# A change to a kernel

A Trainium2 kernel in raw Bass. Each change is traced through the code before it is run; then its result is given, and at the end why.

## The inputs

The reference program's inputs, by name, type and shape:

~~~text
L0_attn_query: float32 [1, 1024, 256]
L0_attn_kv_k: float32 [32, 128, 256]
L0_attn_kv_v: float32 [32, 128, 256]
L0_attn_Wq: float32 [256, 256]
L0_attn_Wo: float32 [256, 256]
L0_ffn_router_w: float32 [8, 256]
L0_ffn_w1: float32 [8, 256, 64]
L0_ffn_w2: float32 [8, 64, 256]
L0_ffn_w3: float32 [8, 256, 64]
L0_c: float32 [1, 256]
L0_wmod: float32 [256, 1536]
L1_attn_key: float32 [2, 256, 256]
L1_attn_value: float32 [2, 256, 256]
L1_attn_Wqkv: float32 [768, 256]
L1_attn_Wproj: float32 [256, 256]
L1_attn_bproj: float32 [256]
L1_ffn_ln1_w: float32 [256]
L1_ffn_ln2_w: float32 [256]
L1_ffn_wq: float32 [256, 2048]
L1_ffn_wk: float32 [256, 2048]
L1_ffn_wv: float32 [256, 2048]
L1_ffn_wo: float32 [2048, 256]
L1_ffn_gate_w: float32 [16, 256]
L1_ffn_eg_w: float32 [16, 176, 256]
L1_ffn_eu_w: float32 [16, 176, 256]
L1_ffn_ed_w: float32 [16, 256, 176]
L1_ffn_sg_w: float32 [352, 256]
L1_ffn_su_w: float32 [352, 256]
L1_ffn_sd_w: float32 [256, 352]
L1_c: float32 [1, 256]
L1_wmod: float32 [256, 1536]
~~~

## The kernel

This version passes the check below. Parts that the changes do not touch are left out, as marked.

~~~python
from contextlib import ExitStack
import numpy as np
import concourse.bass as bass
from concourse import mybir
F32 = mybir.dt.float32
BF16 = mybir.dt.bfloat16
F32R = mybir.dt.float32r
ALU = mybir.AluOpType
ACT = mybir.ActivationFunctionType
AX = mybir.AxisListType
P = 128
T = 1024
# ... lines 13 to 15 left out
H = 16
HD = 16
QH = 512
# ... lines 19 to 23 left out
class Room:
    def __init__(self, nc, ctx, tag, cleared):
        self.nc, self.ctx, self.tag, self.cleared, self.sems = nc, ctx, tag, cleared, []
        ctx.callback(self.end)
    def end(self):
# ... lines 29 to 32 left out
        self.cleared[:] = [self.nc.alloc_semaphore(name=f"{self.tag}_held{n}", num=n) for n in numbers]
    def sb(self, name, shape, dt=F32):
        return self.ctx.enter_context(self.nc.sbuf_tensor(f"{self.tag}_{name}", shape, dt))
    def sem(self, name):
        self.sems.append(self.nc.alloc_semaphore(name=f"{self.tag}_{name}"))
        return self.sems[-1]
    def block(self):
        return self.ctx.enter_context(self.nc.Block())
CLEARED = []
def send_rows(eng, strips, rows, sources, h, per_strip, loaded):
    at = HD * (h % 8)
    for n in strips:
        cols = slice(0, T) if per_strip is None else slice(n * per_strip, (n + 1) * per_strip)
        for m, src in enumerate(sources):
            row = STRIP * n + HD * m
            eng.dma_start(rows[row:row + HD, :].bitcast(F32), src[at:at + HD, h // 8, cols].bitcast(F32)).then_inc(loaded, 16)
DIRECT = (H - 2, H - 1)
class Merge:
    PARTS = ((0, 8, 0), (8, DIRECT[0], 1))
    PIECES = ((0, 8), (8, 12), (12, DIRECT[0]))
    STEPS = 20
    PAIRS = 12
    def __init__(self, room, psum, ident, o_dram, den_dram, o_stored, o_full, o_out, s1_free, chunks, o, w_dram, gate, x, bias_dram=None):
        self.psum, self.ident, self.o_dram, self.den_dram, self.w_dram = psum, ident, o_dram, den_dram, w_dram
        self.o_stored, self.o_full, self.o_out, self.s1_free, self.chunks = o_stored, o_full, o_out, s1_free, chunks
        self.o, self.gate, self.x, self.bias_dram = o, gate, x, bias_dram
        sb, sem = room.sb, room.sem
        self.o4 = sb("o4", [P, DC, 4, T])
        self.w = sb("w", [P, DC, D])
        self.w_direct = sb("w_direct", [P, 2, D + 1])
        self.den4 = sb("den4", [P, 2, 4, P])
        self.den = sb("den", [P, 2, P])
        self.rec = sb("rec", [P, 2, P])
        self.rec_wide = sb("rec_wide", [P, T])
        self.rec_token = sb("rec_token", [P, self.STEPS])
        self.bias = sb("bias", [P, D]) if bias_dram is not None else None
        parts = range(len(self.PARTS))
        self.den_loaded, self.sums_loaded, self.den_steps, self.sum_steps = (
            [sem(f"{n}{i}") for i in parts] for n in ("den_loaded", "sums_loaded", "den_steps", "sum_steps"))
        self.rec_ready, self.rec_stored, self.wide_loaded, self.o_ready = (
            [sem(f"{n}{i}") for i in parts] for n in ("rec_ready", "rec_stored", "wide_loaded", "o_ready"))
        self.w_clear, self.w_loaded, self.w_gated, self.sel_ready = sem("w_clear"), sem("w_loaded"), sem("w_gated"), sem("sel_ready")
        self.out_full, self.out_free, self.token_ready = sem("out_full"), sem("out_free"), sem("token_ready")
        self.bias_loaded, self.bias_scaled, self.bias_done = (
            (sem(n) for n in ("bias_loaded", "bias_scaled", "bias_done")) if bias_dram is not None else (None, None, None))
    def rows(self, n):
        lo, hi, c = self.PARTS[n]
        return slice(0, HD * (hi - lo))
    def den_rows(self, n):
        lo, hi, c = self.PARTS[n]
        return slice(0, 8 * (hi - lo))
    def place(self, lo, hi):
        n = 0 if lo < self.PARTS[0][1] else 1
        first = self.PARTS[n][0]
        return n, self.PARTS[n][2], slice(HD * (lo - first), HD * (hi - first)), slice(8 * (lo - first), 8 * (hi - first))
    def piece_dram(self, lo, hi):
        return self.o_dram[lo:hi, :, :].rearrange("h p t -> (h p t)").rearrange("(p h t) -> p h t", p=P, t=T)
    def load_weights(self, sp):
        for lo, hi in self.PIECES + ((DIRECT[0], H),):
            n, c, rows, den_rows = self.place(lo, hi)
            sp.dma_start(self.w[rows, c, :], self.w_dram[HD * lo:HD * hi, :].rearrange("(h d) n -> d h n", d=HD)).then_inc(self.w_loaded, 16)
        if self.bias is not None:
            sp.dma_start(self.bias[:, :], self.bias_dram.broadcast_to([P, D])).then_inc(self.bias_loaded, 16)
    def store(self, sp, u):
        h, half = u // 2, u % 2
        lo, hi = next(piece for piece in self.PIECES if piece[0] <= h < piece[1])
        sp.dma_start(self.piece_dram(lo, hi)[:, h - lo, half * QH:(half + 1) * QH], self.o_out[:, half, :]).then_inc(self.o_stored[half], 16)
    def load_direct(self, sp, g):
        if g == 0:
            sp.wait_ge(self.w_clear, 1)
        sp.dma_start(self.w_direct[32 * g:32 * g + HD, :, 0:D],
                     self.w_dram[HD * DIRECT[0]:HD * H, :].rearrange("(h d) n -> d h n", d=HD)).then_inc(self.w_loaded, 16)
    def store_reciprocals(self, sp, n):
        lo, hi, c = self.PARTS[n]
        sp.wait_ge(self.rec_ready[n], 1)
        sp.dma_start(self.den_dram[lo:hi, :].rearrange("h (c n) -> (h c) n", n=P), self.rec[self.den_rows(n), n, :]).then_inc(self.rec_stored[n], 16)
    def widen(self, sp, n):
# ... lines 110 to 112 left out
        for lo, hi in self.PIECES:
            if self.place(lo, hi)[0] == n:
                rows = self.place(lo, hi)[2]
                sp.dma_start(self.rec_wide[rows, :], self.den_dram[lo:hi, :].unsqueeze(0).broadcast_to([HD, hi - lo, T])).then_inc(self.wide_loaded[n], 16)
    def load_den(self, sp, lo, hi):
        n, c, rows, den_rows = self.place(lo, hi)
        for stored in self.o_stored:
# ... lines 120 to 122 left out
    def load_sums(self, sp, lo, hi, strips):
        n, c, rows, den_rows = self.place(lo, hi)
        for stored in self.o_stored:
# ... lines 126 to 154 left out
    def gate_weights(self, pool):
        gate = self.gate.unsqueeze(1).broadcast_to([P, 2, D])
        pool.wait_ge(self.w_loaded, 128)
        pool.tensor_tensor(self.w[:, :, :], self.w[:, :, :], gate, ALU.mult).then_inc(self.w_gated, 1)
        pool.tensor_tensor(self.w_direct[:, :, 0:D], self.w_direct[:, :, 0:D], gate, ALU.mult).then_inc(self.w_gated, 1)
        pool.wait_ge(self.w_gated, 2)
    def scale_bias(self, pool):
        pool.wait_ge(self.bias_loaded, 16)
        pool.tensor_tensor(self.bias[:, :], self.bias[:, :], self.gate, ALU.mult).then_inc(self.bias_scaled, 1)
# ... lines 164 to 168 left out
    def select(self, dve):
        by_strip = self.ident[:, :].rearrange("p (g r) -> p r g", r=32)
# ... lines 171 to 180 left out
    def add_out(self, dve, k):
        bank = k % 4
        dve.wait_ge(self.out_full, k + 1)
        if k == 0 and self.bias is not None:
# ... lines 185 to 198 left out
    def product(self, pe, k):
        bank = k % 4
        if k == 0:
            pe.wait_ge(self.s1_free, self.chunks)
            pe.wait_ge(self.w_gated, 2)
            pe.wait_ge(self.sel_ready, 2)
        if k >= 4:
            pe.wait_ge(self.out_free, k - 3)
        if self.is_pair(k):
            i = k - self.PAIRS
            if i == 0:
                for ready in self.o_ready:
                    pe.wait_ge(ready, 1)
            deep = self.rows(1)
            for a in range(2):
                token, out = slice((2 * i + a) * P, (2 * i + a + 1) * P), self.psum[:, bank, a * D:(a + 1) * D]
                pe.matmul(out, self.o[:, 0, token], self.w[:, 0, :], start=(a == 0), stop=False)
                mm = pe.matmul(out, self.o[deep, 1, token], self.w[deep, 1, :], start=False, stop=(a == 1))
            mm.then_inc(self.out_full, 1)
            return
        t, n = self.tile_of(k), int(k >= 8)
        pe.wait_ge(self.o_full, 2 * DIRECT[n] + t // 4 + 1)
        pe.matmul(self.psum[:, bank, 0:D + 1], self.o_out[:, 2 * n + t // 4, (t % 4) * P:(t % 4 + 1) * P], self.w_direct[:, n, :],
                  start=True, stop=True).then_inc(self.out_full, 1)
class Attention:
    def __init__(self, nc, ctx, psum, ident, ident_bf, tag, nkt, nb, o_dram, k_dram=None, v_dram=None, v_sb=None):
        self.nc, self.psum, self.ident, self.ident_bf, self.nkt, self.nb = nc, psum, ident, ident_bf, nkt, nb
        self.k_dram, self.v_dram, self.v_sb, self.o_dram = k_dram, v_dram, v_sb, o_dram
        self.per_strip = nkt * P // 2
        self.steps = nkt // 2
        self.shift = 6
        self.turn_at = nkt - 6
        self.nch = nkt * P // 1024
        self.ring = 3
        self.group = 4
        self.pring = 2 * self.group
        self.groups = nkt // self.group
        self.us = 2 * H
        self.chunks = self.us * self.steps
        self.early = 2
        self.room = room = Room(nc, ctx, tag, CLEARED)
        sb, sem = room.sb, room.sem
        if k_dram is not None:
            self.k_in = sb("k_in", [P, self.per_strip], F32)
            self.v_in = sb("v_in", [P, nkt * HD], F32)
        self.k_rows = sb("k_rows", [P, nb, self.per_strip], F32R)
        self.q_rows = sb("q_rows", [P, nb, T], F32R)
        self.v_ext = sb("v_ext", [P, nb, nkt, 32], F32)
        self.probs = sb("probs", [P, self.pring, QH], F32)
        self.o_out = sb("o_out", [P, 4, QH], F32)
# ... lines 249 to 254 left out
        self.q_max = sb("q_max", [P, 2, QH], F32R)
# ... lines 256 to 260 left out
        self.q_loaded = [sem(f"q_loaded{b}") for b in range(nb)]
        self.v_loaded = sem("v_loaded")
        self.v_ready = sem("v_ready")
        self.zeros_ready = sem("zeros_ready")
        self.table_loaded = sem("table_loaded")
        self.v_const = sem("v_const")
        self.s1_full = sem("s1_full")
        self.s1_free = sem("s1_free")
        self.neg_ready = sem("neg_ready")
        self.max_steps = sem("max_steps")
        self.max_ready = sem("max_ready")
        self.turned = sem("turned")
        self.row_ready = sem("row_ready")
        self.q_set = sem("q_set")
        self.turn_const = sem("turn_const")
        self.s2_full = sem("s2_full")
        self.exp_done = sem("exp_done")
        self.pv_done = sem("pv_done")
        self.o_full = sem("o_full")
        self.o_stored = [sem(f"o_stored{b}") for b in range(2)]
    def merging(self, den_dram, o, w_dram, gate, x, bias_dram=None):
        return Merge(self.room, self.psum, self.ident, self.o_dram, den_dram, self.o_stored, self.o_full, self.o_out,
                     self.s1_free, self.chunks, o, w_dram, gate, x, bias_dram)
    def out_buffer(self, u):
        return u - 2 * DIRECT[0] if u >= 2 * DIRECT[0] else u % 2
    def steps_after(self, u, g):
        if self.groups >= 8:
            s = (u - 2 * DIRECT[1]) * self.groups + g - 6
            if 0 <= s < 6:
                return range(2 * s, 2 * s + 2)
            return range(s + 6, s + 7) if 6 <= s < 10 else range(0)
        s = (u - 2 * DIRECT[1]) * self.groups + g + 1
        return range(2 * s, 2 * s + 2) if 0 <= s < 5 else range(0)
    def filling(self, j):
        return j + (j >= self.turn_at)
    def bank_of(self, n):
        return 4 + n % self.ring
    def strip_of(self, j, rows):
        return slice(STRIP * (j % 2), STRIP * (j % 2) + rows)
    def load_k(self, sp, h):
        keys = self.k_dram[HD * h:HD * h + HD, :]
# ... lines 302 to 308 left out
    def split_keys(self, pool, h):
        b = h % self.nb
        pool.wait_ge(self.k_loaded, 96 * (h + 1))
        pool.tensor_tensor(self.k_rows[:, b, :], self.k_in[:, :], self.zeros[:, 0:1].broadcast_to([P, self.per_strip]),
                           ALU.add).then_inc(self.k_high, 1)
        pool.wait_ge(self.k_high, h + 1)
        for s in range(2):
            low = slice(STRIP * s + LOW_K, STRIP * s + MROW)
            pool.tensor_tensor(self.k_rows[low, b, :], self.k_in[low, :], self.k_rows[low, b, :],
                               ALU.subtract).then_inc(self.k_split, 1)
        pool.wait_ge(self.k_split, 2 * h + 2)
    def copy_v(self, pool, h):
        b = h % self.nb
        if self.v_sb is None:
            pool.wait_ge(self.v_loaded, 16 * (h + 1))
            v = self.v_in[:, :].rearrange("p (k d) -> p k d", d=HD)
        else:
            v = self.v_sb[:, h, :, :]
        if h >= self.nb:
            pool.wait_ge(self.o_full, 2 * (h - self.nb + 1))
        z = self.zeros[:, :].rearrange("p (k d) -> p k d", d=HD)
        pool.tensor_tensor(self.v_ext[:, b, :, 0:HD], v, z, ALU.add).then_inc(self.v_ready, 1)
    def clear_queries(self, pool):
        pool.memset(self.q_rows[:, :, :].bitcast(F32), 0.0).then_inc(self.q_set, 1)
    def clear(self, pool):
        pool.memset(self.max_bf[:, :, :, :, :], 0.0).then_inc(self.turn_const, 1)
        pool.memset(self.v_ext[:, :, :, :], 0.0).then_inc(self.v_const, 1)
        pool.wait_ge(self.v_const, 1)
        pool.memset(self.v_ext[:, :, :, HD:HD + 1], 1.0).then_inc(self.v_const, 1)
    def first_keys(self, pool):
        pool.memset(self.k_in[:, :], 1.0).then_inc(self.k_set, 1)
        pool.wait_ge(self.k_set, 1)
        pool.memset(self.zeros[:, :], 0.0).then_inc(self.zeros_ready, 1)
        pool.wait_ge(self.zeros_ready, 1)
        self.clear_queries(pool)
        self.clear(pool)
        self.split_keys(pool, 0)
# ... lines 346 to 352 left out
    def run(self, block, load_q, load_kr, q_loads, merge, projection, front=None):
        psum, nkt, nb, steps, groups, group, us = self.psum, self.nkt, self.nb, self.steps, self.groups, self.group, self.us
        q_rows, k_rows = self.q_rows, self.k_rows
        ahead = steps + self.shift
        raw = self.v_sb is None
        first_heads = min(nb, 3)
        in_slots = sum(len(self.steps_after(u, g)) for u in range(us) for g in range(groups))
        def heads_split(u):
            return min(H, self.early + u + 1, nb + u // 2)
        @block.sync
        def _(sp):
            sp.wait_ge(self.q_set, 1)
            projection.queries_done(sp)
            for h in range(first_heads):
                strips = (0,) if h == 0 else (0, 1)
                load_q(sp, strips, q_rows[:, h, :], h, self.q_loaded[h])
                if not raw:
                    if h == 0:
                        sp.wait_ge(self.k_set, 1)
                        projection.chunk_done(sp, 0)
                    load_kr(sp, strips, k_rows[:, h, :], h, self.q_loaded[h])
                if raw and h == 0:
                    sp.wait_ge(self.k_split, 2)
                    self.load_k(sp, 1)
            got = first_heads
            if raw:
                sp.wait_ge(self.v_ready, 1)
                self.load_v(sp, 1)
                for h in range(2, self.early + 1):
                    sp.wait_ge(self.k_split, 2 * h)
                    self.load_k(sp, h)
                    sp.wait_ge(self.v_ready, h)
                    self.load_v(sp, h)
            sent = self.early + 1 if raw else H
            for u in range(2 * DIRECT[0]):
                sp.wait_ge(self.o_full, u + 1)
                merge.store(sp, u)
                if got < min(H, nb + (u + 1) // 2):
                    if got == 8:
                        projection.chunk_done(sp, 1)
                    load_q(sp, (0, 1), q_rows[:, got % nb, :], got, self.q_loaded[got % nb])
                    if not raw:
                        load_kr(sp, (0, 1), k_rows[:, got % nb, :], got, self.q_loaded[got % nb])
                    got += 1
                while sent < min(H, heads_split(u) + 1):
                    sp.wait_ge(self.k_split, 2 * sent)
                    self.load_k(sp, sent)
                    sp.wait_ge(self.v_ready, sent)
                    self.load_v(sp, sent)
                    sent += 1
                if u == 2:
                    merge.load_weights(sp)
# ... lines 405 to 421 left out
            if front is not None:
                sp.wait_ge(front.extra_loaded, 16)
        @block.gpsimd
        def _(pool):
            def split_max(u):
# ... lines 427 to 432 left out
                rest = self.max_rest[:, :].unsqueeze(2).broadcast_to([P, 4, 2])
# ... lines 434 to 438 left out
                pool.tensor_tensor(bf[:, :, :, MROW + 1], rest, zero, ALU.add).then_inc(self.max_steps, 1)
                pool.wait_ge(self.max_steps, u * 3 + 3)
                pool.tensor_tensor(bf[:, :, :, MROW + 2], rest, bf[:, :, :, MROW + 1], ALU.subtract).then_inc(self.max_ready, 1)
# ... lines 442 to 446 left out
            if raw:
# ... lines 448 to 458 left out
            for u in range(us):
                if u + 1 < us:
                    split_max(u + 1)
                for h in range(done, heads_split(u)):
                    self.copy_v(pool, h)
                    if raw:
                        self.split_keys(pool, h)
                done = heads_split(u)
                if u == 3 and front is not None:
                    front.make_gates(pool, merge.rec_wide)
                if u == 6 and merge.bias is not None:
                    merge.scale_bias(pool)
                if u in (8, 9) and merge.bias is not None:
# ... lines 472 to 485 left out
        def _(pe):
            def first_wait(n):
                u, c = n // steps, n % steps
                if n >= 2:
                    pe.wait_ge(self.s1_free, n - 1)
                if c == 0 and u % 2 == 0:
                    h = u // 2
                    pe.wait_ge(self.q_loaded[h % nb], 16 * q_loads * (h // nb + 1))
                    if raw:
                        pe.wait_ge(self.k_split, 2 * h + 2)
            def first_half(n, s):
                u, c = n // steps, n % steps
                b, half, qt, ch = (u // 2) % nb, u % 2, c // self.nch, c % self.nch
                q0, k0 = half * QH + qt * P, ch * 512
# ... lines 500 to 502 left out
            def bank_free(u, n):
# ... lines 504 to 507 left out
                if n - self.ring == self.turn_at:
                    if u + 1 < us:
# ... lines 510 to 513 left out
            def turn_maxima(u):
                b, half, bank = (u // 2) % nb, u % 2, self.bank_of(self.turn_at)
                bank_free(u - 1, self.turn_at)
                if u == 0:
                    pe.wait_ge(self.turn_const, 2)
                pe.matmul(psum[0:QMAX_ROWS, bank, :], self.ident_r[0:STRIP + MROW, 0:QMAX_ROWS],
                          q_rows[0:STRIP + MROW, b, half * QH:(half + 1) * QH], start=True, stop=False)
                pe.wait_ge(self.max_ready, u + 1)
                for t in range(4):
                    parts = self.max_bf[:, u % 2, t, :, :].rearrange("p s r -> p (s r)")
                    mm = pe.matmul(psum[0:QMAX_ROWS, bank, t * P:(t + 1) * P], parts[:, 0:QMAX_ROWS], self.ident_bf[:, :], start=False, stop=(t == 3))
                mm.then_inc(self.turned, 1)
            def pv_group(u, n):
                b = (u // 2) % nb
                pe.wait_ge(self.exp_done, u * nkt + group * (n + 1))
                if n == 0:
                    if u > 0:
                        pe.wait_ge(self.o_full, u)
                    pe.wait_ge(self.v_ready, u // 2 + 1)
                for j in range(group * n, group * (n + 1)):
                    g, block_at = j % 4, (j % 2) * (nkt // 2) + j // 2
                    mm = pe.matmul(psum[32 * g:32 * g + 32, 7, :], self.v_ext[:, b, block_at, :], self.probs[:, j % self.pring, :],
                                   start=(j < 4), stop=(j >= nkt - 4))
                mm.then_inc(self.pv_done, 1)
            def second_wait(u, j):
                bank_free(u, self.filling(j))
                if j == 0:
                    pe.wait_ge(self.row_ready, u + 1)
            def second_chunk(u, j):
                b, k0, rows = (u // 2) % nb, (j // 2) * P, self.strip_of(j, SROWS)
                pe.matmul(psum[:, self.bank_of(self.filling(j)), :], k_rows[rows, b, k0:k0 + P],
                          self.q_max[rows, u % 2, :], start=True, stop=True).then_inc(self.s2_full, 1)
            def slot(u, g):
                j = group * g
                one = u * steps + 2 * g + ahead
# ... lines 549 to 551 left out
                if one < self.chunks:
# ... lines 553 to 557 left out
                if j + 2 == self.turn_at and u + 1 < us:
                    turn_maxima(u + 1)
                if two < self.chunks:
# ... lines 561 to 572 left out
                elif u > 0:
                    pv_group(u - 1, groups - 1)
# ... lines 575 to 577 left out
            if front is not None:
# ... lines 579 to 582 left out
            for n in range(ahead):
# ... lines 584 to 588 left out
                if front is not None:
                    front.later_products(pe, n)
            projection.banks_free(pe)
            if front is not None:
# ... lines 593 to 596 left out
            for u in range(us):
                for g in range(groups):
                    slot(u, g)
            pv_group(us - 1, groups - 1)
            for k in range(in_slots, merge.STEPS):
                merge.product(pe, k)
        @block.vector
        def _(dve):
            def first_pass_chunk(n):
                u, c = n // steps, n % steps
                dve.wait_ge(self.s1_full, n + 1)
                dve.tensor_reduce(self.max_part[:, u % 2, c // self.nch, c % self.nch:c % self.nch + 1],
                                  psum[:, 2 * (n % 2):2 * (n % 2) + 2, :], AX.XY, ALU.max).then_inc(self.s1_free, 1)
                if c == steps - 1:
                    dve.wait_ge(self.s1_free, n + 1)
                    if u >= 2:
                        dve.wait_ge(self.max_ready, u - 1)
# ... lines 614 to 619 stand in the diff
                    dve.wait_ge(self.o_stored[half], 16 * (u // 2))
                dve.tensor_copy(self.o_out[:, self.out_buffer(u), :], psum[:, 7, :]).then_inc(self.o_full, 1)
            dve.tensor_copy(self.ident_r[:, :], self.ident[:, :]).then_inc(self.turn_const, 1)
            merge.select(dve)
            projection.low_parts(dve)
            for n in range(ahead):
                first_pass_chunk(n)
            for u in range(us):
                for s in range(steps):
                    if s == 2 and u > 0:
                        take_sums(u - 1)
                        if u == 2 * DIRECT[1]:
                            merge.reciprocals(dve, 1)
                    n = u * steps + s + ahead
                    if n < self.chunks:
                        first_pass_chunk(n)
                    if s % 2 == 1:
                        for k in self.steps_after(u, s // 2):
                            merge.add_out(dve, k)
                if u == 20:
                    merge.reciprocals(dve, 0)
            take_sums(us - 1)
# ... lines 642 to 645 left out
        def _(act):
            def put_row(u):
                act.wait_ge(self.turned, u + 1)
                act.activation(self.q_max[0:QMAX_ROWS, u % 2, :], psum[0:QMAX_ROWS, self.bank_of(self.turn_at), :],
                               ACT.Copy).then_inc(self.row_ready, 1)
# ... lines 651 to 653 left out
            if not raw:
                load_table()
            projection.high_queries(act)
            projection.queries_done(act)
            act.wait_ge(self.q_set, 1)
            load_q(act, (1,), q_rows[:, 0, :], 0, self.q_loaded[0])
            if not raw:
                projection.high_keys(act)
                projection.chunk_done(act, 0)
                act.wait_ge(self.k_set, 1)
                load_kr(act, (1,), k_rows[:, 0, :], 0, self.q_loaded[0])
            projection.high_parts(act, 1)
            if raw:
                load_table()
            projection.values(act)
            if front is not None:
# ... lines 670 to 678 stand in the diff
                    if p >= self.pring and p % group == 0:
# ... lines 680 to 685 stand in the diff
    COLS = ((0, 0), (0, 1), (0, 3), (0, 4), (1, 0), (1, 1))
    ROWS = ((0, 2), (0, 5), (1, 2), (1, 5), (1, 3), (1, 4))
    ROW_BANKS = (4, 5, 7)
    COL_BANK = 6
    def __init__(self, room, psum, space, ident, ident_bf, mod_col, mod_row, gates, x, h_t, wq):
        self.psum, self.ident, self.ident_bf, self.mod_col, self.mod_row, self.gates = psum, ident, ident_bf, mod_col, mod_row, gates
        self.x, self.h_t, self.wq = x, h_t, wq
        space = space[:, :, :, :].rearrange("p c g t -> p (c g t)")
        self.wmod = space[:, 0:24 * D].rearrange("p (l c n) -> p l c n", l=2, c=DC)
        self.xn = space[:, 24 * D:(24 + TT) * D].rearrange("p (t n) -> p t n", n=D)
        sb, sem = room.sb, room.sem
        self.c = sb("c", [P, 2 * DC])
        self.c_exp = sb("c_exp", [P, 2 * DC])
        self.c_silu = sb("c_silu", [P, 2 * DC])
        self.c_wide = sb("c_wide", [P, 2 * DC, P])
        self.ones = sb("ones", [P, P])
        self.ones_bf = sb("ones_bf", [P, P], BF16)
        self.root = sb("root", [P, 1])
        self.stats = sb("stats", [P, TT, 6])
        self.mv = sb("mv", [P, TT, 2])
        self.var = sb("var", [P, TT])
        self.rstd = sb("rstd", [P, TT])
        self.shift = sb("shift", [P, TT])
        self.c_loaded, self.id_loaded, self.extra_loaded, self.wq_loaded = (sem(n) for n in ("c_loaded", "id_loaded", "extra_loaded", "wq_loaded"))
        self.x_loaded = [sem(f"x_loaded{i}") for i in range(2)]
        self.w_loaded = [sem(f"w_loaded{i}") for i in range(3)]
        self.exp_ready, self.silu_steps, self.ones_ready, self.wide_ready = (sem(n) for n in ("exp_ready", "silu_steps", "ones_ready", "wide_ready"))
        self.root_table, self.id_cast = sem("root_table"), sem("id_cast")
        self.cols_full, self.cols_taken, self.later_full, self.later_taken = (sem(n) for n in ("cols_full", "cols_taken", "later_full", "later_taken"))
        self.steps, self.var_ready, self.std_ready, self.rstd_ready = (sem(n) for n in ("steps", "var_ready", "std_ready", "rstd_ready"))
        self.even_ready, self.odd_ready, self.turned_x, self.h_taken = (sem(n) for n in ("even_ready", "odd_ready", "turned_x", "h_taken"))
        self.gate_steps = sem("gate_steps")
        groups = [("col", i, c) for i in range(2, len(self.COLS)) for c in range(DC)] + [("row", i, 0) for i in range(len(self.ROWS))]
        self.groups = sorted(groups, key=lambda g: (self.COLS if g[0] == "col" else self.ROWS)[g[1]][0])
        self.first_chunk = 2
    def register(self, block, attention, c_dram, wmod_dram, ident_dram, x_dram, extra_dram, extra, wq_dram):
        first = 2 * D
        @block.sync
        def _(sp):
# ... lines 725 to 730 left out
            sp.dma_start(self.ident[:, :], ident_dram).then_inc(self.id_loaded, 16)
# ... lines 732 to 743 left out
        def _(pe):
# ... lines 745 to 754 left out
            for t in range(TT):
# ... lines 756 to 759 left out
                for c in range(DC):
                    mm = pe.transpose(self.psum[:, 2 * c + t // 4, (t % 4) * P:(t % 4 + 1) * P],
                                      self.xn[:, t, c * P:(c + 1) * P], self.ident[:, :])
# ... lines 763 to 802 left out
        def _(act):
# ... lines 804 to 812 left out
            act.activation(self.ident_bf[:, :], self.ident[:, :], ACT.Copy).then_inc(self.id_cast, 1)
# ... lines 814 to 841 left out
    def later_products(self, pe, n):
        at = n - self.first_chunk
        if not 0 <= at < len(self.groups):
            return
        kind, i, c = self.groups[at]
# ... lines 847 to 851 left out
        if at == len(self.groups) - 1:
# ... lines 853 to 857 left out
    def take_later(self, act):
# ... lines 859 to 862 left out
        for n in range(2):
            act.activation(self.mod_row[:, 2 * n:2 * n + 2, :].rearrange("p a n -> p (a n)"), self.psum[:, self.ROW_BANKS[n], :],
                           ACT.Copy).then_inc(self.later_taken, 1)
        act.activation(self.mod_row[:, 4, :], self.psum[:, self.ROW_BANKS[2], 0:D], ACT.Copy).then_inc(self.later_taken, 1)
# ... lines 867 to 886 left out
def keep_busy(pe, psum, ident_bf, n, bank=7):
    for _ in range(n):
        pe.matmul(psum[:, bank, 0:P], ident_bf[:, :], ident_bf[:, :], start=True, stop=True)
def normalise(nc, psum, tag, x, ident, rms, scale_col, bias_col, h_t, h_bf=None, scale_row=None, bias_row=None,
              h_nat=None, loads=(), busy=None):
    two = scale_row is not None
    with ExitStack() as ctx:
# ... lines 894 to 910 left out
        def _(dve):
# ... lines 912 to 954 left out
            if h_bf is not None:
# ... lines 956 to 960 left out
        def _(pe):
            if busy is not None:
                keep_busy(pe, psum, busy, 80)
            for t in range(TT):
                pe.wait_ge(xn_ready, t + 1)
                for c in range(DC):
                    mm = pe.transpose(psum[:, 2 * c + t // 4, (t % 4) * P:(t % 4 + 1) * P],
                                      xn[:, t, c * P:(c + 1) * P], ident[:, :])
                mm.then_inc(turned, 1)
            if busy is not None:
                keep_busy(pe, psum, busy, 20)
        @block.scalar
        def _(act):
# ... lines 974 to 976 left out
            for i in range(2):
                act.wait_ge(turned, 4 * i + 4)
                for c in range(DC):
                    act.activation(h_t[:, c, i * 512:(i + 1) * 512], psum[:, 2 * c + i, :], ACT.Identity,
                                   scale=scale_col[:, c:c + 1],
                                   bias=bias_col[:, c:c + 1] if bias_col is not None else 0.0).then_inc(taken, 1)
            act.wait_ge(taken, 4)
class Projection:
    def __init__(self, room, psum, h_t, w, names, highs, lows, v_sb=None):
        self.psum, self.h_t, self.w, self.names, self.highs, self.lows, self.v_sb = psum, h_t, w, names, highs, lows, v_sb
        sem = room.sem
        self.full, self.high_done, self.low_done = sem("full"), sem("high_done"), sem("low_done")
        self.v_full, self.v_taken = (sem("v_full"), sem("v_taken")) if v_sb is not None else (None, None)
        self.pieces = [(i, c, half) for c in range(DC) for i in range(len(highs)) for half in range(2)]
        self.tiles = TT if v_sb is not None else 0
# ... lines 992 to 995 left out
    def products(self, pe, front=None):
        for n, (i, c, half) in enumerate(self.pieces):
            if n >= 4:
                pe.wait_ge(self.low_done, n - 3)
            if front is not None:
# ... lines 1001 to 1014 left out
    def banks_free(self, pe):
        if self.v_sb is not None:
# ... lines 1017 to 1023 left out
    def high_parts(self, act, c, which=(0, 1)):
        for n, (i, chunk, half) in enumerate(self.pieces):
            if chunk == c and i in which:
                act.wait_ge(self.full, n + 1)
                act.activation(self.highs[i][:, c, half * 512:(half + 1) * 512], self.psum[:, 4 + n % 4, :], ACT.Copy,
                               scale=0.25 if i == 0 else 1.0).then_inc(self.high_done, 1)
    def values(self, act):
        for t in range(self.tiles):
            act.wait_ge(self.v_full, t + 1)
            act.activation(self.v_sb[:, :, t, :], self.psum[:, 4 + t % 4, 0:D].rearrange("p (h d) -> p h d", d=HD),
                           ACT.Copy).then_inc(self.v_taken, 1)
    def low_parts(self, dve):
        for n, (i, c, half) in enumerate(self.pieces):
            cut = slice(half * 512, (half + 1) * 512)
# ... lines 1038 to 1065 left out
def route(nc, psum, tag, h_t, w, ident, ident_bf, n_exp, top, n_rows, cw_dram):
    with ExitStack() as ctx:
# ... lines 1068 to 1084 left out
        def _(pe):
# ... lines 1086 to 1093 left out
            for t in range(TT):
                mm = pe.transpose(psum[0:n_exp, 1 + t // 4, (t % 4) * P:(t % 4 + 1) * P], e[:, t, :], ident[:, :])
# ... lines 1096 to 1109 left out
def experts_low(nc, psum, h_t, h_bf, w_router, w_in, w2_in, ident, ident_bf, gate, x):
    ff, hid, n_exp, top = 64, 512, 8, 2
    mt = hid // P
    with ExitStack() as ctx:
# ... lines 1114 to 1144 left out
        def _(pe):
# ... lines 1146 to 1156 left out
            def turn(t):
# ... lines 1158 to 1160 left out
                for m in range(mt):
                    mm = pe.transpose(psum[:, turned_bank(t), m * P:(m + 1) * P], hid_w[:, t % 2, m * P:(m + 1) * P], ident[:, :])
# ... lines 1163 to 1191 left out
        def _(act):
            def hidden(t):
# ... lines 1194 to 1196 left out
                act.activation(x1[:, t % 2, :], psum[:, up_bank(t, 0), :], ACT.Copy).then_inc(x1_done, 1)
                act.activation(x3[:, t % 2, :], psum[:, up_bank(t, 1), :], ACT.Copy).then_inc(x3_done, 1)
                act.wait_ge(x1_done, t + 1)
                act.activation(act1[:, t % 2, :], x1[:, t % 2, :], ACT.Silu).then_inc(silu_done, 1)
            def high(t):
# ... lines 1202 to 1204 left out
                act.activation(hid_parts[:, t % 2, 0, :, :].rearrange("p m n -> p (m n)"), psum[:, turned_bank(t), :],
                               ACT.Copy).then_inc(hid_hi, 1)
            for i in range(2):
                act.activation(w_bf[:, i, :, :], w_in[:, i, :, :], ACT.Copy).then_inc(w_ready, 1)
# ... lines 1209 to 1214 left out
            act.activation(w2_bf[:, :, :], w2_in[:, :, :], ACT.Copy).then_inc(w2_ready, 1)
            act.wait_ge(w2_ready, 1)
            act.activation(w2[:, :, :], w2_bf[:, :, :], ACT.Copy).then_inc(w2_ready, 1)
# ... lines 1218 to 1223 left out
        def _(dve):
# ... lines 1225 to 1237 left out
            def add_pair(i):
# ... lines 1239 to 1241 left out
                dve.tensor_tensor(add[:, i % 2, :].rearrange("p (a n) -> p a n", n=D),
                                  psum[:, y_bank(i), :].rearrange("p (a n) -> p a n", n=D),
                                  gate.unsqueeze(1).broadcast_to([P, 2, D]), ALU.mult).then_inc(add_done, 1)
# ... lines 1245 to 1267 left out
def wide_attention(nc, psum, t_t, qk_in, wv_in, wo_in, qk_dram, wv_dram, wo_dram, mask_dram, ident, x2):
# ... lines 1269 to 1277 left out
    with ExitStack() as ctx:
# ... lines 1279 to 1317 left out
        def piece_in(p, n):
            piece = plan.get(p % (2 * slots))
            if piece is None:
# ... lines 1321 to 1393 left out
        def _(pe):
# ... lines 1395 to 1398 left out
            def project(it, count, what, h, part, bank=6):
# ... lines 1400 to 1405 left out
                for k in range(DC):
                    if what != "v":
                        cut, at = slice(part * 512, (part + 1) * 512), ("qk".index(what) * DC + k) * FD
# ... lines 1409 to 1427 left out
            def turn(it, h, i):
                pe.wait_ge(exp_done, it * (2 * slots) + (slots * h + i + 1))
                for part in range(turned_banks(i)):
                    if h > 0 or i > 4 * part:
                        pe.wait_ge(pt_lo, it * (2 * turned_head) + (turned_to(h, i - 1, part) if i > 4 * part else turned_to(h - 1, slots - 1, part)))
                    for j in range(4 * part, min(4 * part + 4, i + 1)):
                        mm = pe.transpose(psum[:, 4 + part, (j % 4) * P:(j % 4 + 1) * P],
                                          probs[:, i % 2, j * P:(j + 1) * P], ident[:, :])
# ... lines 1436 to 1486 left out
        def _(act):
            def take_projection(it, count, what, h, at, bank=6):
                act.wait_ge(proj_full, it * pieces + (count + 1))
                act.activation(piece_of(what, h, at, 0), psum[:, bank, :], ACT.Copy,
                               scale=FF_SCALE if what == "q" else 1.0).then_inc(proj_hi, 1)
            def take_turned(it, h, i):
                for bank in range(turned_banks(i)):
                    act.wait_ge(turned, it * (2 * turned_head) + turned_to(h, i, bank))
                    act.activation(turned_of(i, bank, 0), turned_from(i, bank), ACT.Copy).then_inc(pt_hi, 1)
            def slot(it, p, n):
# ... lines 1497 to 1501 left out
                if use and use[1] == "av":
                    act.wait_ge(av_full, it * 4 + (2 * use[0] + use[2] + 1))
                    act.activation(ao[:, 0, :], psum[:, 7, :], ACT.Copy).then_inc(ao_hi, 1)
# ... lines 1505 to 1509 left out
            for half in range(2):
                for c in range(DC):
                    cut = slice(half * 512, (half + 1) * 512)
                    act.activation(t_parts[:, 0, c, cut], t_t[:, c, cut], ACT.Copy).then_inc(t_hi, 1)
# ... lines 1514 to 1517 left out
        def _(dve):
# ... lines 1519 to 1531 left out
            def invert(it, h, half):
                dve.wait_ge(exp_done, it * (2 * slots) + (slots * h + 4 * (half + 1)))
                cut = slice(4 * half, 4 * (half + 1))
# ... lines 1535 to 1559 left out
            for half in range(2):
                for c in range(DC):
                    cut = slice(half * 512, (half + 1) * 512)
# ... lines 1563 to 1569 left out
def experts_high(nc, psum, t_t, gu_in, dn_in, gu_dram, down_dram, cw_dram, ident, x2, gate, x, out_dram):
# ... lines 1571 to 1574 left out
    with ExitStack() as ctx:
# ... lines 1576 to 1624 left out
        def _(pe):
# ... lines 1626 to 1659 left out
            for t in range(TT):
                for c in range(DC):
                    mm = pe.transpose(psum[:, t // 2, (t % 2) * D + c * P:(t % 2) * D + (c + 1) * P],
                                      y_t[:, c, t * P:(t + 1) * P], ident[:, :])
                mm.then_inc(y_turned, 1)
        @block.scalar
        def _(act):
            def split_gu(it, n):
# ... lines 1668 to 1671 left out
                act.activation(gu[:, n % 2, 0, :], gu_in[:, n % 2, :], ACT.Copy).then_inc(gu_hi, 1)
            def split_dn(it, n):
                if n >= 2:
                    act.wait_ge(down_done, it * 4 + (2 * n - 2))
                act.activation(dn[:, n % 2, 0, :], dn_in[:, n % 2, :], ACT.Copy).then_inc(dn_hi, 1)
            def position(it, k):
# ... lines 1678 to 1684 left out
                act.activation(hid_parts[:, k % 4, 0, :], hid[:, k % 2, :], ACT.Copy).then_inc(hid_hi, 1)
# ... lines 1686 to 1688 left out
            for half in range(2):
                for c in range(DC):
                    act.activation(t_parts[:, 0, c, half * 512:(half + 1) * 512], t_t[:, c, half * 512:(half + 1) * 512],
                                   ACT.Copy).then_inc(t_hi, 1)
# ... lines 1693 to 1695 left out
            for c in range(DC):
                for half in range(2):
                    act.activation(y_t[:, c, half * 512:(half + 1) * 512], psum[:, 4 + 2 * c + half, :], ACT.Copy).then_inc(y_taken, 1)
        @block.gpsimd
        def _(pool):
# ... lines 1701 to 1710 left out
            pool.tensor_tensor(x2[:, :, :], x2[:, :, :], gate.unsqueeze(1).broadcast_to([P, TT, D]), ALU.mult).then_inc(x2_added, 1)
# ... lines 1712 to 1714 left out
        def _(dve):
# ... lines 1716 to 1725 left out
            for half in range(2):
                for c in range(DC):
                    dve.wait_ge(t_hi, DC * half + c + 1)
                    cut = slice(half * 512, (half + 1) * 512)
# ... lines 1730 to 1732 left out
            for i in range(TT // 2):
                g = gated[:, i % 2, :].rearrange("p (a n) -> p a n", n=D)
                dve.wait_ge(y_turned, 2 * i + 2)
                dve.tensor_tensor(g, psum[:, i, :].rearrange("p (a n) -> p a n", n=D),
                                  gate.unsqueeze(1).broadcast_to([P, 2, D]), ALU.mult).then_inc(gated_done, 1)
                dve.wait_ge(gated_done, i + 1)
                dve.tensor_tensor(x[:, 2 * i:2 * i + 2, :], x[:, 2 * i:2 * i + 2, :], g, ALU.add).then_inc(x_done, 1)
def adaln_two_layers(nc, i, out):
    CLEARED.clear()
    with ExitStack() as ctx:
        def sb(name, shape, dt=F32):
            return ctx.enter_context(nc.sbuf_tensor(name, shape, dt))
        def scratch(name, shape, dt=F32):
            return nc.dram_tensor(name, shape, dt, kind="Internal").ap()
        psum = ctx.enter_context(nc.psum_tensor("psum", [P, 8, 512], F32))
        x = sb("x", [P, TT, D])
        h_t = sb("h_t", [P, DC, T])
        ident = sb("ident", [P, P])
# ... lines 1751 to 1761 left out
        def chunks(src):
            return src.rearrange("(c p) n -> p c n", p=P)
        with ExitStack() as part:
            with ExitStack() as core:
                attention = Attention(nc, core, psum, ident, ident_bf, "a0", nk0 // P, 3, o0, i["k0"], i["v0"])
# ... lines 1767 to 1771 left out
                wq = core.enter_context(nc.sbuf_tensor("wq", [P, DC, 1, D], F32))
                front = Front(attention.room, psum, merge.o4, ident, ident_bf, mod_col, mod_row, gates, x, h_t, wq[:, :, 0, :])
                projection = Projection(attention.room, psum, h_t, wq, 1, (q_high,), (q_low,))
                with nc.Block() as block:
                    front.register(block, attention, i["c"], i["wmod"], i["ident"], i["x"], i["ln_w"], ln_w[:, :], chunks(i["wq0"]))
                    attention.run(block, load_q, None, 6, merge, projection, front)
        with ExitStack() as part:
# ... lines 1779 to 1782 left out
            normalise(nc, psum, "n1", x, ident, False, mod_col[:, 6:8], mod_col[:, 4:6], h_t, h_bf,
                      loads=[(w_router[:, :, :], chunks(i["router0"])),
                             (w_up[:, 0, :, :], chunks(i["w1"])), (w_up[:, 1, :, :], chunks(i["w3"])),
                             (w_down[:, :, :], chunks(i["w2"]))], busy=ident_bf)
            experts_low(nc, psum, h_t, h_bf, w_router, w_up, w_down, ident, ident_bf, gates[:, 1, :], x)
        with ExitStack() as part:
            with ExitStack() as core:
                v_sb = core.enter_context(nc.sbuf_tensor("v_sb", [P, H, TT, HD], F32))
                attention = Attention(nc, core, psum, ident, ident_bf, "a1", T // P, 4, o1, v_sb=v_sb)
# ... lines 1792 to 1798 left out
                with ExitStack() as front:
                    wqkv = front.enter_context(nc.sbuf_tensor("wqkv", [P, DC, 3, D], F32))
                    normalise(nc, psum, "n2", x, ident, False, mod_col[:, 10:12], mod_col[:, 8:10], h_t,
                              loads=[(wqkv[:, :, :, :].rearrange("p c i n -> p c (i n)"), chunks(i["wqkv1"]))], busy=ident_bf)
                    projection = Projection(attention.room, psum, h_t, wqkv, 3, (q_high, k_high), (q_low, k_low), v_sb)
# ... lines 1804 to 1806 left out
        with ExitStack() as part:
# ... lines 1808 to 1811 left out
            normalise(nc, psum, "n3", x, ident, True, ln_w[:, 0:2], None, h_t, None, mod_row[:, 5, :], mod_row[:, 4, :], x2,
                      [(qk_in[:, :], i["wqk2"][0, :, :]), (wv_in[:, :], i["wv2"][0, :, :]), (wo_in[:, :], i["wo2"][0, :, :])], ident_bf)
            wide_attention(nc, psum, h_t, qk_in, wv_in, wo_in, i["wqk2"], i["wv2"], i["wo2"], i["mask"], ident, x2)
# ... lines 1815 to 1817 left out
            normalise(nc, psum, "n4", x2, ident, True, ln_w[:, 2:4], None, h_t,
                      loads=[(w_router[:, :, :], chunks(i["router1"])), (gu_in[:, 0, :], i["w_gu"][0]), (dn_in[:, 0, :], i["w_dn"][0])], busy=ident_bf)
            route(nc, psum, "r1", h_t, w_router, ident, ident_bf, EXPERTS, TOP, EXPERTS + 2, cw1)
            experts_high(nc, psum, h_t, gu_in, dn_in, i["w_gu"], i["w_dn"], cw1, ident, x2, gates[:, 3, :], x, out)
def laid_out(a):
# ... lines 1823 to 1837 left out
    out = {
# ... lines 1839 to 1841 left out
        "ident": np.eye(P, dtype=np.float32),
# ... lines 1843 to 1867 left out
~~~

## The check

Each version is built for the chip and then run in the instruction-level simulator with its race detector on. The run must end, and the outputs must be finite and agree with the reference within bounds. A version can fail by a data race, a semaphore race, a deadlock, NaN or inf, wrong values, a read of memory that it has not written, or a refusal by the build. The simulator fills memory that was never written with NaN and refuses most reads of bytes that still belong to an earlier tile.

## Change 1, to the kernel above

~~~diff
--- before.py
+++ after.py
@@ -614,6 +614,8 @@
                     dve.tensor_reduce(self.neg_max[:, u % 2, :], self.max_part[:, u % 2, :, :], AX.X, ALU.max,
                                       negate=True).then_inc(self.neg_ready, 1)
             def take_sums(u):
+                if u % 2 == 1 and not raw:
+                    return
                 half = u % 2
                 dve.wait_ge(self.pv_done, (u + 1) * groups)
                 if 2 <= u < 2 * DIRECT[1]:
@@ -670,9 +672,16 @@
                 front.take_later(act)
             act.wait_ge(self.table_loaded, 1)
             put_row(0)
+            def take_odd_sums(u):
+                act.wait_ge(self.pv_done, (u + 1) * groups)
+                if 2 <= u < 2 * DIRECT[1]:
+                    act.wait_ge(self.o_stored[1], 16 * (u // 2))
+                act.activation(self.o_out[:, self.out_buffer(u), :], psum[:, 7, :], ACT.Copy).then_inc(self.o_full, 1)
             for u in range(us):
                 for j in range(nkt):
                     p = u * nkt + j
+                    if j == group and u > 0 and u % 2 == 0 and not raw:
+                        take_odd_sums(u - 1)
                     if j == self.turn_at and u + 1 < us:
                         put_row(u + 1)
                     act.wait_ge(self.s2_full, p + 1)
@@ -680,6 +689,8 @@
                         act.wait_ge(self.pv_done, (p - self.pring) // group + 1)
                     act.activation(self.probs[:, p % self.pring, :], psum[:, self.bank_of(self.filling(j)), :],
                                    ACT.Exp).then_inc(self.exp_done, 1)
+            if not raw:
+                take_odd_sums(us - 1)
 LN_EPS = 1e-5
 RMS_EPS = 1e-6
 class Front:
~~~

### Trace

1. The diff, in its order.
- `take_sums`: on DVE, odd `u` returns at once when `not raw`. Touches bank 7, `o_out`, `pv_done`, `o_stored[1]`, `o_full`.
- New `take_odd_sums(u)` on ACT: same two waits, `ACT.Copy` from bank 7 to `o_out`, increment of `o_full`.
- A call at `j == group` for even `u > 0`.
- A call `take_odd_sums(us - 1)` after the ACT loop.

2. Numbers. `raw = self.v_sb is None`: a0 is raw, so every guard leaves it as it was. a1 has `nkt = T // P = 8`, so steps 4, groups 2, group 4, pring 8, us 32, turn_at 2, ahead 10.

3. Is every odd u taken exactly once? ACT at (2,4) takes 1, at (4,4) takes 3, at (30,4) takes 29; the tail takes 31. DVE takes 0, 2, ..., 30, the last at u=31, s=2. Its trailing `take_sums(us - 1)` returns. That makes 32 increments of `o_full`, as `2 * DIRECT[n] + t // 4 + 1` at most 32 needs.

4. `o_full` now has two incrementing engines. Can one overtake the other, so that a wait is met by the wrong one? DVE's increment for u=2 makes 3. PE's `pv_group(3, 0)` does `pe.wait_ge(self.o_full, u)`, so 3, before its matmuls. ACT waits `pv_done >= (3+1)*2 = 8`, reached only after those matmuls. So ACT's fourth increment follows the third. Then `pv_group(4, 0)` waits for 4, and DVE waits `pv_done >= 10`. The increments form one chain, and the count still names the same u. No semaphore race.

5. Does the ACT placement close a cycle? At (2,4) ACT waits `pv_done >= 4`, from `pv_group(1, 1)`, issued in slot (2,0) by `elif u > 0: pv_group(u - 1, groups - 1)`. That needs `exp_done >= 16`, already issued by ACT. The old wait for p = 20 is `(20 - 8) // 4 + 1 = 4`: the very same threshold. It is only taken earlier, ahead of `s2_full`. Chunk j=3 has filling 4 and reuses the bank of filling 1, freed by exp j=1, also done; `put_row(u + 1)` at j=2 comes before too. `pv_group(2, 0)` wants `exp_done >= 20` (j=0..3 done) and `o_full >= 2`, which this call supplies. Some slot lines are left out, but the equal threshold limits the new dependency.

6. `o_stored[1] >= 16 * (u // 2)`: u=3 needs 16, from store(1), which SP issues after `o_full >= 2`. u=29 needs 224, fourteen odd stores, the last being store(27). SP's non-raw loop has no k_split loads, since `sent` is H. SP's left-out merge steps may wait on DVE's reciprocals; DVE had the same store dependency before, and `reciprocals(dve, 0)` at the end of u=20 needs no later odd copy by any printed line.

7. Tail. Product 4 is in slot (30,1) and waits 30, supplied by ACT at (30,4) after `pv_group(29, 1)` in slot (30,0). Products 8 and 9 in slot (31,1) wait 31, supplied by DVE at (31, s=2). DVE's earlier `add_out` of 6 and 7 needs products from slot (31,0) only. For 31, PE issues `pv_group(31, 1)` before product 10 onward, ACT sees `pv_done >= 64`, and `o_full` reaches 32. No hang.

8. `o_out` places: odd u below 28 use 1; 29 uses 1; 31 uses 3. Even u use 0 and 2. The engines never write the same buffer. Place 3 has no earlier writer or reader, so the skipped wait at 31 costs nothing.

9. Bank 7: ACT reads after the full `pv_done`; PE's overwrite waits `o_full`; DVE's next read is behind `pv_done`. The four 32-row products cover all 128 partitions, so nothing unwritten is read. The Trainium skill (PSUM) lets ScalarE read PSUM; the table sets page places copy in every set, so Exp's table stays valid.

10. What did the removed DVE waits also order? `o_full` no longer implies DVE progress at odd u. Its printed consumers guard `q_rows`, `k_rows` and `v_ext`, read by PE before `pv_done`, and bank 7 and `o_out`. For `max_part`, chunks 0 to 9 already run with no `take_sums` between them, so its reuse at chunk 8 never rested on these waits; `neg_max` has its own `max_ready` wait. Bodies of `widen` and `reciprocals` are partly left out and stay unjudged.

11. Weighing: no fault found. The riskiest new access is ACT's read of bank 7 between DVE's reads, with a shared counter; `pe.wait_ge(self.o_full, u)` in `pv_group` closes both. A residual chance lies in left-out merge lines. The forecast is a pass.

Verdict before the run: it passes the check (chance of passing: 89 in 100).

### Result

The version passed the check. It also gave the right result on a Trainium2 chip.

## Why change 1 passed

A near version failed with a data race:

~~~text
PsumBankConflict: PSUM bank conflict (core 0): DVE READ(psum) and the earlier Activation READ(psum) both use PSUM bank 7, partitions 0-31, and nothing orders them: the earlier instruction is Activation instruction #1175 and engine DVE is only synchronized with Activation instructions through #1171.
Prior Instruction I-14188 : ACT Activation wait:S[a1_pv_done]>=2 out=[dt.float32@a1_o_out_set+256:[[2048, 128], [1, 256]]] in=[dt.float32@psum_set+3840:[[4096, 128], [1, 256]], 0, 1, 0] func=ActivationFunctionType.Copy  update:S[a1_o_full]++1
[cut]
~~~

From that version to this one (the hunks that bear on the fault; 6 others are left out):

~~~diff
--- before.py
+++ after.py
@@ -530,5 +529,5 @@
                 if n == 0:
                     if u > 0:
-                        pe.wait_ge(self.o_full, self.o_parts * u)
+                        pe.wait_ge(self.o_full, u)
                     pe.wait_ge(self.v_ready, u // 2 + 1)
                 for j in range(group * n, group * (n + 1)):
@@ -616,10 +615,11 @@
                                       negate=True).then_inc(self.neg_ready, 1)
             def take_sums(u):
+                if u % 2 == 1 and not raw:
+                    return
                 half = u % 2
                 dve.wait_ge(self.pv_done, (u + 1) * groups)
                 if 2 <= u < 2 * DIRECT[1]:
                     dve.wait_ge(self.o_stored[half], 16 * (u // 2))
-                mine = slice(0, QH // self.o_parts)
-                dve.tensor_copy(self.o_out[:, self.out_buffer(u), mine], psum[:, 7, mine]).then_inc(self.o_full, 1)
+                dve.tensor_copy(self.o_out[:, self.out_buffer(u), :], psum[:, 7, :]).then_inc(self.o_full, 1)
             dve.tensor_copy(self.ident_r[:, :], self.ident[:, :]).then_inc(self.turn_const, 1)
             merge.select(dve)
@@ -673,15 +673,14 @@
             act.wait_ge(self.table_loaded, 1)
             put_row(0)
-            def take_half(u):
+            def take_odd_sums(u):
                 act.wait_ge(self.pv_done, (u + 1) * groups)
                 if 2 <= u < 2 * DIRECT[1]:
-                    act.wait_ge(self.o_stored[u % 2], 16 * (u // 2))
-                rest = slice(QH // 2, QH)
-                act.activation(self.o_out[:, self.out_buffer(u), rest], psum[:, 7, rest], ACT.Copy).then_inc(self.o_full, 1)
+                    act.wait_ge(self.o_stored[1], 16 * (u // 2))
+                act.activation(self.o_out[:, self.out_buffer(u), :], psum[:, 7, :], ACT.Copy).then_inc(self.o_full, 1)
             for u in range(us):
                 for j in range(nkt):
                     p = u * nkt + j
-                    if j == group and u > 0 and self.o_parts == 2:
-                        take_half(u - 1)
+                    if j == group and u > 0 and u % 2 == 0 and not raw:
+                        take_odd_sums(u - 1)
                     if j == self.turn_at and u + 1 < us:
                         put_row(u + 1)
~~~

Bank 7 now has two evacuating engines, so the change could most easily have broken by DVE and ACT touching that bank together. For a given `u` only one engine reads it: `if u % 2 == 1 and not raw: return` against `take_odd_sums(u - 1)` under `u % 2 == 0 and not raw`. Neighbouring units are separated by `pe.wait_ge(self.o_full, u)` in `pv_group`. PE cannot refill bank 7 for `u` until the other engine's copy of `u - 1` has incremented `o_full`, and the next reader waits on `pv_done` from that refill.

The near version gave each unit to both engines: DVE read `psum[:, 7, mine]` and ACT read `psum[:, 7, rest]`, both behind the same `pv_done` threshold. The printed ACT instruction waits `a1_pv_done>=2`, so it is `take_half(0)`. Its 256 columns from +256 are the second half. The DVE partner is cut off and is likely the copy in `take_sums(0)`. Waiting afterwards for both increments with `self.o_parts * u` did not order the two reads.

The rule comes from the message and agrees with the Trainium skill's PSUM page: two engines on one bank and quadrant collide, read against read and disjoint columns included.

The trace in hindsight. The forecast was right. Steps 4 and 9 decided it, with the chain `o_full`, PE refill, `pv_done`, next copy. The recount agrees: 32 increments, thresholds 4 and 10, `exp_done` 16 and 20, 224 for fourteen odd stores, and 10 products in the slots.

The doubts left open about hidden lines are settled by the run: step 6 on SP's merge waits and step 10 on `widen` and `reciprocals`. Steps 5 and 7 also leaned on partly unseen lines, the body of `slot` and `tile_of`. The right result on the chip settles that this version works there too; no chip run of the near version is shown.

To carry over. When PSUM evacuation is shared between DVE and ACT, check that the two engines' reads of one bank and quadrant are ordered: splitting by columns behind one wait leaves a collision, while splitting by unit works if each refill waits for the previous copy and the next copy waits for the refill.
